# A change to a kernel

A Trainium2 kernel in raw Bass. Each change is traced through the code before it is run; then its result is given, and at the end why.

## The inputs

From the reference program:

~~~python
kernel_name = 'mk_xattn_ffn_d4_seqx_r4_f731e7'
~~~

The reference program's inputs, by name, type and shape:

~~~text
x: float32 [2, 1024, 256]
ctx_1024: float32 [2, 64, 256]
itok_BxS_8_8191: int32 [2, 1024]
itok_BxS2_1_8191: int32 [2, 64]
mask_BxSxS2_if1: int32 [2, 1024, 64]
L0_xattn_w_cq: float32 [256]
L0_xattn_b_cq: float32 []
L0_xattn_w_c: float32 [256]
L0_xattn_b_c: float32 []
L0_xattn_w_q: float32 [256]
L0_xattn_b_q: float32 []
L0_xattn_W_l: float32 [256, 1024]
L0_xattn_b_l: float32 [256]
L0_ffn_wqkv: float32 [2, 256, 1536]
L0_ffn_q_scale: float32 [2, 64]
L0_ffn_k_scale: float32 [2, 64]
L0_ffn_wo: float32 [2, 512, 256]
L0_ffn_ln_g: float32 [2, 256]
L0_ffn_ln_b: float32 [2, 256]
L0_ffn_w1: float32 [2, 256, 1364]
L0_ffn_b1: float32 [2, 1364]
L0_ffn_w2: float32 [2, 682, 256]
L0_ffn_b2: float32 [2, 256]
L1_ffn_w_router: float32 [8, 256]
L1_ffn_w_gate: float32 [512, 256]
L1_ffn_w_down: float32 [8, 256, 512]
L2_xattn_w_q: float32 [256, 256]
L2_xattn_b_q: float32 [256]
L2_xattn_w_k: float32 [256, 256]
L2_xattn_b_k: float32 [256]
L2_xattn_w_v: float32 [256, 256]
L2_xattn_b_v: float32 [256]
L2_xattn_w_o: float32 [256, 256]
L2_xattn_b_o: float32 [256]
L2_ffn_clip_x: float32 [1]
L2_ffn_clip_down: float32 [1]
L2_ffn_w_gate: float32 [704, 256]
L2_ffn_w_up: float32 [704, 256]
L2_ffn_w_down: float32 [256, 704]
L3_xattn_W_q: float32 [256, 256]
L3_xattn_W_k: float32 [256, 256]
L3_xattn_W_v: float32 [256, 256]
L3_xattn_W_o: float32 [256, 256]
L3_ffn_gate_w: float32 [256, 8]
L3_ffn_w1: float32 [8, 256, 512]
L3_ffn_w2: float32 [8, 512, 256]
~~~

## The kernel

This version passes the check below. Parts that the changes do not touch are left out, as marked.

~~~python
from contextlib import ExitStack
import numpy as np
import concourse.bass as bass
from concourse import mybir
ALU = mybir.AluOpType
ACT = mybir.ActivationFunctionType
AX = mybir.AxisListType
F32 = mybir.dt.float32
BF16 = mybir.dt.bfloat16
I32 = mybir.dt.int32
U32 = mybir.dt.uint32
P = 128
# ... lines 13 to 20 left out
class Signal:
    def __init__(self, sem):
        self.sem, self.base, self.per = sem, LIFT, 0
# ... lines 24 to 26 left out
    def at(self, turn, k=1):
        return turn * self.per + (self.base + k)
    def before(self, turn, k=1):
        return turn * self.per + (self.base + k - self.per)
    def close(self, turns=1):
        self.base += self.per * turns
class Chain:
    def __init__(self, sem):
        self.sem = sem
    def begin(self, engine):
        self.engine, self.n = engine, 0
# ... lines 38 to 46 left out
def memory(e, ctx, stage):
    return lambda name, shape, dt=F32: ctx.enter_context(e.nc.sbuf_tensor(f"{stage}_{name}", shape, dt))
# ... lines 49 to 52 left out
class Signals:
    def __init__(self, new):
# ... lines 55 to 57 left out
        self.c_ready = new("c_ready")
# ... lines 59 to 111 left out
        self.row_copied = new("row_copied")
# ... lines 113 to 136 left out
        self.up_w_ready = new("up_w_ready")
# ... lines 138 to 140 left out
def build(nc, dram, out):
    with ExitStack() as ctx:
        def sem(name):
            return ctx.enter_context(nc.semaphore(name))
# ... lines 145 to 197 left out
def end(turns, *signals):
    for n in signals:
        n.close(turns)
# ... lines 201 to 260 left out
def pipeline(engine, order, turns, width, item, first, step, cuts=None, wait=None, depth=3):
    ahead = -(-(depth - 1) // width)
    def turn(at, left):
        order.begin(engine)
        for n in range(width):
            step(item(at, n), *(item(at + (n + m) // width, (n + m) % width) if (n + m) // width <= left else None
                                for m in range(1, depth)))
    cuts = cuts or [0, turns - ahead]
    for n, (start, stop) in enumerate(zip(cuts[:-1], cuts[1:])):
        if wait:
            wait(n)
        if n == 0:
            with engine.Fori(0, 1) as at:
                order.begin(engine)
                first(*(item(at + m // width, m % width) for m in range(depth - 1)))
        with engine.Fori(start, stop) as at:
            turn(at, ahead)
    for left in reversed(range(ahead)):
        with engine.Fori(turns - 1 - left, turns - left) as at:
            turn(at, left)
def turns_of_tiles(engine, order, first, step, depth=3):
    pipeline(engine, order, TILES, 1, lambda it, n: it, first, step, depth=depth)
def tiles(engine, order, first, step, depth=3):
    pipeline(engine, order, TILES, BATCH, Tile, first, step, depth=depth)
class Ahead:
    def __init__(self, e, stage, given):
        self.given, self.loaded, self.all = given, e.dma_sem(f"{stage}_loaded"), 16 * len(given)
def load_ahead(e, sp, *stages):
    for ahead in stages:
        for to, of in ahead.given:
# ... lines 291 to 686 left out
    for at, first, n in ((0, 0, FULL), (FULL, HID, FULL), (2 * FULL, FULL, LAST), (2 * FULL + GATES_AT, HID + FULL, LAST)):
        sp.dma_start(w1[:, :, at:at + n], of[..., first:first + n].rearrange("l p c n -> (l p) c n")).then_inc(loaded, 16)
LAYERS = 2
HALF = TILES // 2
# ... lines 691 to 697 left out
def l0_ffn(e, ffn):
    nc, s, d, ps = e.nc, e.s, e.dram, e.psum
    dve, act, pool = (e.chain[n] for n in ("dve", "act", "pool"))
    with ExitStack() as ctx:
# ... lines 702 to 737 left out
        turns = LAYERS * HALF
# ... lines 739 to 1261 left out
        end(turns, *four, s.scores_psum, s.probs_ready, s.probsT_psum, s.bias_ready, s.pT_act, s.pT_dve, s.hid_psum, s.gate_ready, s.ff_ready)
        end(HALF, s.ln_var, s.ln_rstd)
def load(e, sp, *pairs):
    for to, of in pairs:
# ... lines 1266 to 1400 left out
EXPERTS = 8
MOE_HID = 512
# ... lines 1403 to 1406 left out
WIDTH = 3
CAPACITY_TILES = -(-CAPACITY // P)
DROPPING_TILES = EXPERTS * CAPACITY_TILES
KEEPING_TILES = (BATCH * SEQ * CHOICES + EXPERTS * (P - 1)) // P
assert DROPPING_TILES % WIDTH == 0 and KEEPING_TILES % WIDTH == 0 and CAPACITY_TILES == WIDTH
MAX_TILES = max(DROPPING_TILES, KEEPING_TILES)
# ... lines 1413 to 1415 left out
    at = np.cumsum([0] + [len(r) for r in rows])
    return np.concatenate(rows), [slice(int(a), int(b)) for a, b in zip(at[:-1], at[1:])]
class Moe(Ahead):
    def __init__(self, e, ctx, stage, router, *weights):
        sb = memory(e, ctx, stage + "_in")
# ... lines 1421 to 1426 left out
        super().__init__(e, stage, [(self.router[:, :, 0:EXPERTS], router), (self.number, "expert_number"), (self.const, "expert_constants"),
                                    (self.p_col, "p_col"), (self.tri32, "tri")] + [(w, of) for w, (_, _, of) in zip(self.weights, weights)])
PAIRS = ALL_TILES // 2
class Plan:
    def __init__(self, e, ctx, stage, n_tiles, row_width):
        sb = memory(e, ctx, stage)
        self.c_all = sb("c_all", [P, ALL_TILES, D])
        self.weights = sb("weights", [P, ITEMS])
        self.token = sb("token", [P, n_tiles], U32)
        self.to_pair = sb("to_pair", [P, n_tiles], U32)
        self.rows = sb("rows", [P, n_tiles, row_width])
        self.expert_of = sb("expert_of", [P, n_tiles], I32)
        self.table = e.nc.dram_tensor(f"{stage}_table", (ALL_TILES * P, row_width), F32).ap()
        self.pairs = e.nc.dram_tensor(f"{stage}_pairs", (P * ITEMS, D), F32).ap()
        self.in_pairs = self.pairs.rearrange("(p i) d -> p i d", i=ITEMS)
        self.table_kept = e.dma_sem(f"{stage}_table_kept")
        self.cleared = e.dma_sem(f"{stage}_cleared")
def route(e, ctx, stage, given, plan, n_tiles, w_gate=None, spare=None):
    nc, s, ps = e.nc, e.s, e.ps
    dve = e.chain["dve"]
    sb = memory(e, ctx, stage)
# ... lines 1448 to 1452 left out
    c_all, weights, rows = plan.c_all, plan.weights, plan.rows
# ... lines 1454 to 1478 left out
    above = sb("above", [P, ITEMS, n_tiles + 1])
    in_tile = sb("in_tile", [P, ITEMS, n_tiles], BF16)
    high = sb("high", [P, ITEMS])
    low = sb("low", [P, ITEMS])
    place = sb("place", [P, ITEMS, 3, n_tiles], BF16)
    of_slot = sb("of_slot", [P, 3, n_tiles])
    empty = sb("empty", [P, n_tiles])
    pair_f = sb("pair_f", [P, n_tiles])
    if not dropping:
# ... lines 1488 to 1490 left out
        past = sb("past", [P, n_tiles, E8])
        expert_f = sb("expert_f", [P, n_tiles])
    LOGITS, SUMS, PLACES, HIDDEN = 2, 3, 4, 5
    HBANKS = 3
    table_rows = plan.table.rearrange("(t p) d -> p t d", p=P)
    begin(ALL_TILES, s.c_ready, s.hidden_psum, s.hidden_ready)
    begin(PAIRS, s.cT_psum, s.cT_ready)
    begin(1, s.ones_set, s.logits_psum, s.max_ready, s.probs_ready, s.routed, s.sums_psum, s.in_tile_ready, s.choice_placed, s.placed, s.prep_psum)
    with nc.Block() as block:
        @block.sync
        def _(sp):
            if dropping:
                sp.wait_ge(s.ones_set.sem, s.ones_set.at(0))
                for g in range(GROUPS):
                    sp.dma_start(plan.in_pairs[:, g * ITEMS // GROUPS:(g + 1) * ITEMS // GROUPS, :],
                                 rows[:, ALL_TILES:ALL_TILES + ITEMS // (2 * GROUPS), :].rearrange("p t (a d) -> p (t a) d", d=D))\
                      .then_inc(plan.cleared, 16)
                for g in range(PAIRS):
                    sp.wait_ge(s.hidden_ready.sem, s.hidden_ready.at(0, 2 * g + 2))
                    sp.dma_start(table_rows[:, 2 * g:2 * g + 2, :], rows[:, 2 * g:2 * g + 2, :]).then_inc(plan.table_kept, 16)
            else:
                for g in range(PAIRS):
                    sp.wait_ge(s.c_ready.sem, s.c_ready.at(0, 2 * g + 2))
                    sp.dma_start(table_rows[:, 2 * g:2 * g + 2, :], c_all[:, 2 * g:2 * g + 2, :]).then_inc(plan.table_kept, 16)
        @block.gpsimd
        def _(p):
# ... lines 1517 to 1521 left out
            p.tensor_tensor(place[:, :, 2, :], in_tile[:], const[:, of_choice].unsqueeze(2).broadcast_to((P, ITEMS, n_tiles)), ALU.mult)\
             .then_inc(s.choice_placed.sem, 1)
        @block.tensor
        def _(pe):
# ... lines 1526 to 1548 left out
            for g in range(1, PAIRS):
                transposes(g)
                logits(g - 1)
            logits(PAIRS - 1).then_inc(s.logits_psum.sem, 1)
# ... lines 1553 to 1563 left out
            for i in range(ITEMS):
                mm = pe.matmul(ps[PLACES][:, 0:3 * n_tiles], in_row[:, i, :], place[:, i, :, :].rearrange("p c n -> p (c n)"),
# ... lines 1566 to 1568 left out
        def _(act_):
            for g in range(PAIRS):
# ... lines 1571 to 1580 left out
        def _(v):
# ... lines 1582 to 1602 left out
                dve.link(v.tensor_reduce(top[:, c, :], values[:, c, :, :], AX.X, ALU.max))
                dve.link(v.tensor_tensor(equal[:], values[:, c, :, :], by_expert(top[:, c, :]), ALU.is_equal))
                dve.link(v.tensor_tensor(equal[:], equal[:], numbers, ALU.mult))
                dve.link(v.tensor_reduce(index[:], equal[:], AX.X, ALU.min))
                dve.link(v.tensor_tensor(hots[:, :, c, :], numbers, by_expert(index[:]), ALU.is_equal))
                if c == 0:
                    dve.link(v.scalar_tensor_tensor(values[:, 1, :, :], hots[:, :, 0, :], MASKED, values[:, 0, :, :], ALU.mult, ALU.add))
            v.tensor_tensor(chosen[:], hots[:, :, 0, :], hots[:, :, 1, :], ALU.add).then_inc(s.routed.sem, 1)
            if dropping:
                v.wait_ge(s.routed.sem, s.routed.at(0))
                dve.link(v.tensor_tensor(comb[:], values[:, 0, :, :], chosen[:], ALU.mult))
            else:
                v.tensor_tensor(pair[:, 1, :], top[:, 1, :], top[:, 0, :], ALU.subtract).then_inc(s.max_ready.sem, 1)
                v.wait_ge(s.probs_ready.sem, s.probs_ready.at(0))
                dve.link(v.tensor_scalar(den[:], pair[:, 1, :], 1.0, None, ALU.add))
                dve.link(v.reciprocal(pair[:, 0, :], den[:]))
                dve.link(v.tensor_tensor(pair[:, 1, :], pair[:, 1, :], pair[:, 0, :], ALU.mult))
                dve.link(v.tensor_tensor(comb[:], hots[:, :, 0, :], by_expert(pair[:, 0, :]), ALU.mult))
                dve.link(v.tensor_tensor(equal[:], hots[:, :, 1, :], by_expert(pair[:, 1, :]), ALU.mult))
                dve.link(v.tensor_tensor(comb[:], comb[:], equal[:], ALU.add))
            v.wait_ge(s.sums_psum.sem, s.sums_psum.at(0))
            dve.link(v.tensor_copy(flat(scan[:, 0, :, :]), ps[SUMS][:, n8:2 * n8]))
            step, at = 1, 0
            while step < ALL_TILES:
                v.tensor_copy(scan[:, 1 - at, 0:step, :], scan[:, at, 0:step, :])
                dve.link(v.tensor_tensor(scan[:, 1 - at, step:, :], scan[:, at, step:, :], scan[:, at, 0:ALL_TILES - step, :], ALU.add))
                step, at = 2 * step, 1 - at
            count = scan[:, at, ALL_TILES - 1, :]
            dve.link(v.tensor_tensor(flat(rank[:]), flat(scan[:, at, :, :]), ps[SUMS][:, n8:2 * n8], ALU.subtract))
            dve.link(v.tensor_tensor(flat(rank[:]), ps[SUMS][:, 0:n8], flat(rank[:]), ALU.add))
            by_item = lambda a: a.unsqueeze(2).broadcast_to((P, ALL_TILES, CHOICES, E8))
            if dropping:
                dve.link(v.scalar_tensor_tensor(comb[:], rank[:], float(CAPACITY), comb[:], ALU.is_le, ALU.mult))
                dve.link(v.tensor_reduce(weight[:], comb[:], AX.X, ALU.add))
                dve.link(v.tensor_scalar(weight[:], weight[:], 1e-6, None, ALU.add))
                dve.link(v.reciprocal(weight[:], weight[:]))
                dve.link(v.tensor_tensor(comb[:], comb[:], weight[:].unsqueeze(2).broadcast_to((P, ALL_TILES, E8)), ALU.mult))
                dve.link(v.tensor_tensor(scan[:, 0, :, :], rank[:], const[:, of_base].unsqueeze(1).broadcast_to((P, ALL_TILES, E8)), ALU.add))
                dve.link(v.scalar_tensor_tensor(rank[:], rank[:], float(CAPACITY), scan[:, 0, :, :], ALU.is_le, ALU.mult))
            else:
                dve.link(v.tensor_tensor(filled[:], count.unsqueeze(2).broadcast_to((P, E8, ALL_TILES)),
                                         const[:, of_p][:, 0:ALL_TILES].unsqueeze(1).broadcast_to((P, E8, ALL_TILES)), ALU.is_gt))
                dve.link(v.tensor_reduce(base[:], filled[:], AX.X, ALU.add))
                dve.link(v.tensor_copy(ends[:, 0, :], base[:]))
                step, at = 1, 0
                while step < E8:
                    v.tensor_copy(ends[:, 1 - at, 0:step], ends[:, at, 0:step])
                    dve.link(v.tensor_tensor(ends[:, 1 - at, step:], ends[:, at, step:], ends[:, at, 0:E8 - step], ALU.add))
                    step, at = 2 * step, 1 - at
                dve.link(v.tensor_tensor(base[:], ends[:, at, :], base[:], ALU.subtract))
                dve.link(v.tensor_scalar(base[:], base[:], float(P), None, ALU.mult))
                dve.link(v.tensor_tensor(rank[:], rank[:], base[:].unsqueeze(1).broadcast_to((P, ALL_TILES, E8)), ALU.add))
                dve.link(v.tensor_scalar(ends[:, 1 - at, :], ends[:, at, :], float(P), None, ALU.mult))
                dve.link(v.tensor_tensor(past[:], const[:, of_p][:, 0:n_tiles].unsqueeze(2).broadcast_to((P, n_tiles, E8)),
                                         ends[:, 1 - at, :].unsqueeze(1).broadcast_to((P, n_tiles, E8)), ALU.is_ge))
                dve.link(v.tensor_reduce(expert_f[:], past[:], AX.X, ALU.add))
                v.tensor_scalar(plan.expert_of[:], expert_f[:], float(E8 - 1), None, ALU.min)
            dve.link(v.tensor_tensor(prod[:], hots[:], by_item(rank[:]), ALU.mult))
            dve.link(v.tensor_reduce(slot[:].rearrange("p (t c) -> p t c", c=CHOICES), prod[:], AX.X, ALU.add))
            dve.link(v.tensor_tensor(above[:], slot[:].unsqueeze(2).broadcast_to((P, ITEMS, n_tiles + 1)),
                                     const[:, of_p][:, 0:n_tiles + 1].unsqueeze(1).broadcast_to((P, ITEMS, n_tiles + 1)), ALU.is_gt))
            v.tensor_tensor(in_tile[:], above[:, :, 0:n_tiles], above[:, :, 1:], ALU.subtract).then_inc(s.in_tile_ready.sem, 1)
            dve.link(v.tensor_reduce(high[:], above[:], AX.X, ALU.add))
            dve.link(v.tensor_scalar(high[:], high[:], -float(P), float(P - 1), ALU.mult, ALU.add))
            dve.link(v.tensor_tensor(low[:], slot[:], high[:], ALU.add))
            v.tensor_tensor(in_row[:], low[:].unsqueeze(2).broadcast_to((P, ITEMS, P)),
                            const[:, to_p].unsqueeze(1).broadcast_to((P, ITEMS, P)), ALU.is_equal)
            v.tensor_scalar(place[:, :, 0, :], in_tile[:], p_col[:], None, ALU.mult)
            v.tensor_tensor(place[:, :, 1, :], in_tile[:], const[:, of_item].unsqueeze(2).broadcast_to((P, ITEMS, n_tiles)), ALU.mult)\
             .then_inc(s.placed.sem, 1)
            dve.link(v.tensor_tensor(prod[:], hots[:], by_item(comb[:]), ALU.mult))
            v.tensor_reduce(weights[:].rearrange("p (t c) -> p t c", c=CHOICES), prod[:], AX.X, ALU.add)
            v.wait_ge(s.prep_psum.sem, s.prep_psum.at(0))
            dve.link(v.tensor_copy(flat(of_slot[:]), ps[PLACES][:, 0:3 * n_tiles]))
            v.scalar_tensor_tensor(plan.token[:], of_slot[:, 1, :], float(P), of_slot[:, 0, :], ALU.mult, ALU.add)
            v.tensor_scalar(empty[:], of_slot[:, 2, :], 0.0, 2.0 * P * ITEMS, ALU.is_equal, ALU.mult)
            dve.link(v.scalar_tensor_tensor(pair_f[:], of_slot[:, 0, :], float(ITEMS), of_slot[:, 2, :], ALU.mult, ALU.add))
            dve.link(v.scalar_tensor_tensor(pair_f[:], of_slot[:, 1, :], float(CHOICES), pair_f[:], ALU.mult, ALU.add))
            v.scalar_tensor_tensor(plan.to_pair[:], pair_f[:], -1.0, empty[:], ALU.add, ALU.max)
    end(1, s.c_ready, s.cT_psum, s.cT_ready, s.ones_set, s.logits_psum, s.probs_ready, s.routed, s.sums_psum, s.in_tile_ready, s.choice_placed,
# ... lines 1683 to 1689 stand in the diff
QMAX = 127.0
MAGIC = 1.5 * 2.0 ** 23
LOW, HIGH = MAGIC - QMAX - 1.0, MAGIC + QMAX
PIECES = 6
GU_PIECES = 4
class L2Ffn:
    def __init__(self, e, ctx):
        sb = memory(e, ctx, "l2_ffn_kept")
        self.matrices = sb("matrices", [P, DCH * 2 * QI + QCH * D], BF16)
        self.w_guT = self.matrices[:, 0:DCH * 2 * QI].rearrange("p (c n i) -> p c n i", c=DCH, n=2)
        self.w_dT = self.matrices[:, DCH * 2 * QI:].rearrange("p (j d) -> p j d", j=QCH)
        self.gu_scale = sb("gu_scale", [P, 2 * QCH])
        self.d_row = sb("d_row", [P, D])
        self.sig = sb("sig", [P, 2])
        self.magic = sb("magic", [P, 1])
        self.less_magic = sb("less_magic", [P, 1])
class L2Weights(Ahead):
    def __init__(self, e, ctx):
        sb = memory(e, ctx, "l2_ffn_raw")
        self.w_gu = sb("w_gu", [P, 2 * QCH, D])
        self.w_d = sb("w_d", [P, DCH, QI])
        self.clips = sb("clips", [P, 2])
        super().__init__(e, "l2_ffn", ((self.w_gu, "L2_gu"), (self.w_d, "L2_d"), (self.clips, "L2_clips")))
class Quantiser:
    BANK = 6
    def __init__(self, e, ctx, ffn, raw):
        sb = memory(e, ctx, "l2_ffn_weights")
        self.e, self.ffn, self.raw = e, ffn, raw
        self.q_gu = sb("q_gu", [P, 2 * QCH, D], BF16)
        self.q_d = sb("q_d", [P, DCH, QI], BF16)
        self.inv = sb("inv", [P, 2 * QCH + DCH])
        self.d_scale = sb("d_scale", [P, DCH])
        self.diag = sb("diag", [P, DCH, P])
    def begin(self):
        s = self.e.s
        begin(1, s.probs_ready, s.ones_set, s.inv_ready, s.scaled, s.clipped, s.prep_ready, s.prep_psum, s.up_w_ready)
    def end(self):
        s = self.e.s
        end(1, s.probs_ready, s.ones_set, s.inv_ready)
        end(PIECES, s.scaled, s.clipped, s.prep_ready, s.prep_psum, s.up_w_ready)
    def of_piece(self, k, gu, d):
        if k < GU_PIECES:
            own = slice(k * 2 * QCH // GU_PIECES, (k + 1) * 2 * QCH // GU_PIECES)
            return gu[:, own, :]
        return d[:, k - GU_PIECES:k - GU_PIECES + 1, :]
    def constants(self, p):
        p.memset(self.ffn.less_magic[:], -MAGIC)
        p.memset(self.ffn.magic[:], MAGIC).then_inc(self.e.s.ones_set.sem, 1)
    def scales(self, v, dve):
        s, ffn, raw, inv = self.e.s, self.ffn, self.raw, self.inv
        dve.link(v.memset(inv[:], 1.0))
        v.wait_ge(raw.loaded, raw.all)
        v.tensor_reduce(ffn.gu_scale[:], raw.w_gu[:], AX.X, ALU.max, apply_absolute_value=True)
        dve.link(v.tensor_reduce(self.d_scale[:], raw.w_d[:], AX.X, ALU.max, apply_absolute_value=True))
        v.tensor_scalar(ffn.gu_scale[:], ffn.gu_scale[:], 1.0 / QMAX, None, ALU.mult)
        dve.link(v.tensor_scalar(self.d_scale[:], self.d_scale[:], 1.0 / QMAX, None, ALU.mult))
        for n in range(2):
            v.reciprocal(inv[:, n * QCH:n * QCH + QCH - 1], ffn.gu_scale[:, n * QCH:n * QCH + QCH - 1])
            last = slice(n * QCH + QCH - 1, (n + 1) * QCH)
            v.reciprocal(inv[0:QW[-1], last], ffn.gu_scale[0:QW[-1], last])
        v.reciprocal(inv[:, 2 * QCH:], self.d_scale[:]).then_inc(s.inv_ready.sem, 1)
        for ch in range(DCH):
            v.tensor_scalar(self.diag[:, ch, :], self.e.ident[:], self.d_scale[:, ch:ch + 1], None, ALU.mult)
        v.wait_ge(s.probs_ready.sem, s.probs_ready.at(0))
        dve.link(v.tensor_scalar(ffn.sig[:], ffn.sig[:], 1.0, None, ALU.add))
        dve.link(v.reciprocal(ffn.sig[:], ffn.sig[:]))
        v.tensor_scalar(ffn.sig[:], ffn.sig[:], 1.0 / QMAX, None, ALU.mult)
    def sigmoid(self, act_):
        e, s = self.e, self.e.s
        act_.wait_ge(self.raw.loaded, self.raw.all)
        e.nc.scalar.activation(self.ffn.sig[:], self.raw.clips[:], ACT.Exp, scale=-1.0).then_inc(s.probs_ready.sem, 1)
    def scale(self, act_, k):
        e, s, raw = self.e, self.e.s, self.raw
        if k == 0:
            act_.wait_ge(s.inv_ready.sem, s.inv_ready.at(0))
            act_.wait_ge(s.ones_set.sem, s.ones_set.at(0))
        of = self.of_piece(k, raw.w_gu, raw.w_d)
        first = k * 2 * QCH // GU_PIECES if k < GU_PIECES else 2 * QCH + k - GU_PIECES
        for j in range(of.shape[1]):
            sc = e.nc.scalar.activation(of[:, j, :], of[:, j, :], ACT.Identity, scale=self.inv[:, first + j:first + j + 1], bias=self.ffn.magic[:, 0:1])
# ... lines 1770 to 1772 left out
        of = self.of_piece(k, self.raw.w_gu, self.raw.w_d)
# ... lines 1774 to 1811 left out
def shared_hidden_experts(e, ctx, stage, plan, w_down, quantiser):
    nc, s, ps = e.nc, e.s, e.ps
    n_tiles, rows, pairs = DROPPING_TILES, plan.rows, plan.pairs
    hT = memory(e, ctx, stage)("hT", [P, 2, MCH, P])
    gathered = [e.dma_sem(f"{stage}_gathered{t}") for t in range(n_tiles)]
    scattered = e.dma_sem(f"{stage}_scattered")
    OUT = 3
    SCALED_FROM, CLIPPED_FROM, TURNED_FROM = 1, 4, 11
    dve = e.chain["dve"]
    begin(1, s.rowT_psum, s.rowT_ready, s.down_psum, s.y_copied)
    quantiser.begin()
    with nc.Block() as block:
        @block.gpsimd
        def _(p):
            quantiser.constants(p)
            def gather(t):
                p.indirect_dma_start(rows[:, t, :], None, plan.table, bass.IndirectOffsetOnAxis(ap=plan.token[:, t:t + 1], axis=0))\
                 .then_inc(gathered[t], 16)
            p.wait_ge(plan.table_kept, 16 * PAIRS)
            p.wait_ge(plan.cleared, 16 * GROUPS)
            for t in range(HIDDEN_AHEAD):
                gather(t)
            for t in range(n_tiles):
                if t + HIDDEN_AHEAD < n_tiles:
                    gather(t + HIDDEN_AHEAD)
                p.wait_ge(s.y_copied.sem, s.y_copied.at(t))
                p.indirect_dma_start(pairs, bass.IndirectOffsetOnAxis(ap=plan.to_pair[:, t:t + 1], axis=0), rows[:, t, 0:D], None,
                                     bounds_check=P * ITEMS - 1, oob_is_err=False).then_inc(scattered, 16)
            p.wait_ge(scattered, 16 * n_tiles)
        @block.tensor
        def _(pe):
            def transposes(t):
                pe.wait_ge(gathered[t], 16)
                pe.wait_ge(s.rowT_ready.sem, s.rowT_ready.at(t - 3))
                for f in range(MCH):
                    mm = pe.transpose(ps[t % 3][:, f * P:(f + 1) * P], rows[:, t, f * P:(f + 1) * P], e.ident[:])
                mm.then_inc(s.rowT_psum.sem, 1)
            def down_product(t):
                pe.wait_ge(s.rowT_ready.sem, s.rowT_ready.at(t))
                pe.wait_ge(s.y_copied.sem, s.y_copied.at(t - 3))
                for f in range(MCH):
                    mm = pe.matmul(ps[OUT + t % 3][:, 0:D], hT[:, t % 2, f, :], w_down[:, f, t // CAPACITY_TILES, :], start=f == 0, stop=f == MCH - 1)
                mm.then_inc(s.down_psum.sem, 1)
            transposes(0)
            for t in range(n_tiles):
                if t + 1 < n_tiles:
                    transposes(t + 1)
                down_product(t)
                if TURNED_FROM <= t < TURNED_FROM + PIECES:
                    quantiser.turn(pe, t - TURNED_FROM)
        @block.vector
        def _(v):
            dve.begin(v)
            quantiser.scales(v, dve)
            for t in range(n_tiles):
                v.wait_ge(s.rowT_psum.sem, s.rowT_psum.at(t))
                v.wait_ge(s.down_psum.sem, s.down_psum.at(t - 2))
                v.tensor_copy(flat(hT[:, t % 2, :, :]), ps[t % 3]).then_inc(s.rowT_ready.sem, 1)
                if CLIPPED_FROM <= t < CLIPPED_FROM + PIECES:
                    quantiser.clip(v, t - CLIPPED_FROM)
                if TURNED_FROM + 1 <= t < TURNED_FROM + 1 + PIECES:
                    quantiser.take(v, t - TURNED_FROM - 1)
        @block.scalar
        def _(act_):
            quantiser.sigmoid(act_)
            for t in range(n_tiles):
                act_.wait_ge(s.down_psum.sem, s.down_psum.at(t))
                nc.scalar.copy(rows[:, t, 0:D], ps[OUT + t % 3][:, 0:D]).then_inc(s.y_copied.sem, 1)
                if SCALED_FROM <= t < SCALED_FROM + PIECES:
                    quantiser.scale(act_, t - SCALED_FROM)
                if CLIPPED_FROM <= t < CLIPPED_FROM + PIECES:
                    quantiser.round(act_, t - CLIPPED_FROM)
    end(n_tiles, s.rowT_psum, s.rowT_ready, s.down_psum, s.y_copied)
    quantiser.end()
class Slots:
    def __init__(self, turn, j):
        self.turn, self.j, self.k = turn, j, j + 1
def own_experts(e, ctx, stage, plan, n_tiles, up_weight, down_weight):
    nc, s, ps = e.nc, e.s, e.ps
    dve = e.chain["dve"]
    sb = memory(e, ctx, stage)
    turns = n_tiles // WIDTH
    c_all, rows, pairs, expert_of, token, to_pair = plan.c_all, plan.rows, plan.pairs, plan.expert_of, plan.token, plan.to_pair
    row = sb("row", [P, WIDTH, D])
    rowT = sb("rowT", [P, WIDTH, DCH, P])
    upT = sb("upT", [P, WIDTH, MCH, P])
# ... lines 1898 to 1908 stand in the diff
        return engine.value_load(expert_of[0:1, bass.ds(m.turn * WIDTH + m.j, 1)], min_val=0, max_val=EXPERTS - 1)
    with nc.Block() as block:
# ... lines 1911 to 1934 stand in the diff
            def row_transposed(m):
                pe.wait_ge(s.row_copied.sem, s.row_copied.at(m.turn, m.k))
                pe.wait_ge(s.rowT_ready.sem, s.rowT_ready.at(m.turn, m.k - 1))
                for ch in range(DCH):
                    mm = pe.transpose(ps[6][:, ch * P:(ch + 1) * P], row[:, m.j, ch * P:(ch + 1) * P], e.ident[:])
                mm.then_inc(s.rowT_psum.sem, 1)
            def up_product(m):
                pe.wait_ge(s.upT_ready.sem, s.upT_ready.at(m.turn, m.k - WIDTH))
                pe.wait_ge(s.rowT_ready.sem, s.rowT_ready.at(m.turn, m.k))
                pe.wait_ge(s.up_w_ready.sem, s.up_w_ready.at(m.turn, m.k))
                for f in range(MCH):
                    for ch in range(DCH):
                        at = ch * MOE_HID + f * P
                        mm = pe.matmul(ps[m.j][:, f * P:(f + 1) * P], up_w[:, m.j, at:at + P], rowT[:, m.j, ch, :], start=(f, ch) == (0, 0), stop=ch == DCH - 1,
                                       skip_group_check=True)
                mm.then_inc(s.up_psum.sem, 1)
            def down_product(m):
                x = expert(pe, m)
                pe.wait_ge(s.y_copied.sem, s.y_copied.at(m.turn, m.k - WIDTH))
                pe.wait_ge(s.upT_ready.sem, s.upT_ready.at(m.turn, m.k))
                for f in range(MCH):
                    mm = pe.matmul(ps[3 + m.j][:, 0:D], upT[:, m.j, f, :], down_weight(x, f), start=f == 0, stop=f == MCH - 1)
                mm.then_inc(s.down_psum.sem, 1)
            def first(new, after):
                row_transposed(new)
                row_transposed(after)
                up_product(new)
            def step(now, new, after):
                if new:
                    up_product(new)
                if after:
                    row_transposed(after)
                down_product(now)
            pipeline(pe, e.chain["pe"], turns, WIDTH, Slots, first, step)
        @block.scalar
        def _(act_):
            def copy_rowT(m):
                act_.wait_ge(s.rowT_psum.sem, s.rowT_psum.at(m.turn, m.k))
                act_.wait_ge(s.up_psum.sem, s.up_psum.at(m.turn, m.k - WIDTH))
                nc.scalar.copy(flat(rowT[:, m.j, :, :]), ps[6][:, 0:D]).then_inc(s.rowT_ready.sem, 1)
            def silu(m):
                act_.wait_ge(s.up_psum.sem, s.up_psum.at(m.turn, m.k))
                act_.wait_ge(s.down_psum.sem, s.down_psum.at(m.turn, m.k - WIDTH))
                nc.scalar.activation(flat(upT[:, m.j, :, :]), ps[m.j], ACT.Silu).then_inc(s.upT_ready.sem, 1)
            def copy_y(m):
                act_.wait_ge(s.down_psum.sem, s.down_psum.at(m.turn, m.k))
                act_.wait_ge(s.y_free.sem, s.y_free.at(m.turn, m.k - WIDTH))
                nc.scalar.copy(y[:, m.j, :], ps[3 + m.j][:, 0:D]).then_inc(s.y_copied.sem, 1)
            def first(new, after):
                copy_rowT(new)
                copy_rowT(after)
                silu(new)
            def step(now, new, after):
                if new:
                    silu(new)
                if after:
                    copy_rowT(after)
                copy_y(now)
            pipeline(act_, e.chain["act"], turns, WIDTH, Slots, first, step)
        @block.vector
# ... lines 1995 to 2000 stand in the diff
                v.wait_ge(s.up_psum.sem, s.up_psum.at(m.turn, m.k - WIDTH))
                v.tensor_copy(up_w[:, m.j, :], up_weight(x)).then_inc(s.up_w_ready.sem, 1)
            def first(new, after):
                copy_weights(new)
                copy_weights(after)
                copy_row(new)
                copy_row(after)
            def step(now, new, after):
# ... lines 2009 to 2017 stand in the diff
    dve = e.chain["dve"]
    returned = [e.dma_sem(f"{stage}_returned{t}") for t in range(TILES)]
    begin(1, s.x_done)
    if with_stats:
        begin(1, s.ln_var, s.ln_rstd)
    by_batch = lambda a: a.rearrange("p (b t) d -> p b t d", b=BATCH)
    with nc.Block() as block:
        @block.sync
        def _(sp):
            for t in range(TILES):
                sp.dma_start(back.rearrange("p (b t c) d -> p b t (c d)", b=BATCH, c=CHOICES)[:, :, t, :],
                             plan.in_pairs.rearrange("p (b t c) d -> p b t (c d)", b=BATCH, c=CHOICES)[:, :, t, :]).then_inc(returned[t], 16)
            if not with_stats:
                for t in range(TILES):
                    sp.wait_ge(s.x_done.sem, s.x_done.at(t))
                    sp.dma_start(by_batch(e.out)[:, :, t, :], by_batch(e.x[:])[:, :, t, :]).then_inc(e.stored, 16)
                sp.wait_ge(e.stored, TILES * 16)
        @block.gpsimd
        def _(p):
            if with_stats:
                for t in range(TILES):
                    p.wait_ge(s.ln_var.sem, s.ln_var.at(t))
                    p.tensor_tensor(e.rstd[:, t::TILES], e.mean_var[:, t::TILES, 1], e.neg_half[:, 0:BATCH], ALU.pow).then_inc(s.ln_rstd.sem, 1)
        @block.vector
        def _(v):
            dve.begin(v)
            for t in range(TILES):
                v.wait_ge(returned[t], 16)
                for c in range(CHOICES):
                    for b in range(BATCH):
                        i = (t + b * TILES) * CHOICES + c
                        add = v.scalar_tensor_tensor(tile_of(e.x, t, b), back[:, i, :], plan.weights[:, i:i + 1], tile_of(e.x, t, b), ALU.mult, ALU.add)
                    if c < CHOICES - 1:
                        dve.link(add)
                add.then_inc(s.x_done.sem, 1)
                if with_stats:
                    v.wait_ge(s.x_done.sem, s.x_done.at(t))
                    for b in range(BATCH):
                        bn = v.bn_stats(e.bn[:, b, :], tile_of(e.x, t, b))
                    dve.link(bn)
                    for b in range(BATCH):
                        mv = v.bn_aggr(e.mean_var[:, t + b * TILES, :], e.bn[:, b, :])
                    dve.link(mv)
                    v.tensor_tensor(e.mean_var[:, t::TILES, :], e.mean_var[:, t::TILES, :],
                                    e.zero_eps[:].unsqueeze(1).broadcast_to((P, BATCH, 2)), ALU.add).then_inc(s.ln_var.sem, 1)
    end(TILES, s.x_done)
    if with_stats:
        end(TILES, s.ln_var, s.ln_rstd)
def l1_ffn_ahead(e, ctx):
    return Moe(e, ctx, "l1_ffn", "L1_router", ("gate", [P, DCH, MOE_HID], "L1_gate"), ("down", [P, MCH, EXPERTS, D], "L1_down"))
def l1_ffn(e, given, ffn, raw):
    w_gate, w_down = given.weights
    with ExitStack() as ctx:
        plan = Plan(e, ctx, "l1_plan", DROPPING_TILES, MOE_HID)
        with ExitStack() as early:
            route(e, early, "l1_route", given, plan, DROPPING_TILES, w_gate)
        with ExitStack() as early:
            shared_hidden_experts(e, early, "l1_experts", plan, w_down, Quantiser(e, early, ffn, raw))
        back = plan.rows[:, 0:ITEMS // 2, :].rearrange("p t (a d) -> p (t a) d", d=D)
        experts_return(e, "l1_experts", plan, back, True)
PARTS = 3
XH, XD = 16, 16
class Xattn(Ahead):
    def __init__(self, e, ctx, name, biased, before=None):
        sb = memory(e, ctx, name + "in")
        names = ("wk", "wv", "wq", "wo")
        self.own_head = before.own_head if before else sb("own_head", [P, XH // 2])
        self.matrices = before.matrices if before else [sb(n, [P, DCH, D]) for n in names]
        self.wk, self.wv, self.wq, self.wo = self.matrices
        given = [(self.own_head, "own_head")] + [(w, name + n) for w, n in zip(self.matrices, names)]
        if biased:
            self.bq = sb("bq", [P, DCH])
            self.bk = sb("bk", [P, DCH])
            self.bv = sb("bv", [P, D])
            self.bo = sb("bo", [P, D])
            given += [(self.bq, name + "bq"), (self.bk, name + "bk"), (self.bv, name + "bv"), (self.bo, name + "bo")]
        else:
            self.slopes = sb("slopes", [BATCH * XH, 1])
            self.key_pos = sb("key_pos", [BATCH * XH, CTX], I32)
            self.query_pos = sb("query_pos", [ALL_TILES, P], I32)
# ... lines 2098 to 2406 left out
def l2_ffn(e, ffn, *following):
# ... lines 2408 to 2410 left out
    with ExitStack() as ctx:
# ... lines 2412 to 2456 left out
        def pairs(engine, order, first, step):
            pipeline(engine, order, TILES // 2, 2, Pair, first, step)
# ... lines 2459 to 2576 left out
        def quarters(engine, order, first, step):
            pipeline(engine, order, ALL_TILES // FOUR, FOUR, Quarter, first, step, depth=4)
# ... lines 2579 to 2650 left out
def l3_ffn(e, given, spare):
    w1, w2 = given.weights
    with ExitStack() as ctx:
        plan = Plan(e, ctx, "l3_plan", KEEPING_TILES, D)
        with ExitStack() as early:
            route(e, early, "l3_route", given, plan, KEEPING_TILES, spare=spare)
        with ExitStack() as early:
            own_experts(e, early, "l3_experts", plan, KEEPING_TILES, lambda x: w1[:, bass.ds(x, 1), :, :].rearrange("p x c n -> p (x c n)"),
                        lambda x, f: w2[:, bass.ds(x, 1), f, :].rearrange("p x n -> p (x n)"))
        experts_return(e, "l3_experts", plan, plan.rows[:, 0:ITEMS, :], False)
# ... lines 2661 to 2702 left out
    own, before, none = np.where(k <= q, 0, MASKED), np.where(k >= q, 0, MASKED), np.full((P, P), MASKED)
# ... lines 2704 to 2746 left out
~~~

## The check

Each version is built for the chip and then run in the instruction-level simulator with its race detector on. The run must end, and the outputs must be finite and agree with the reference within bounds. A version can fail by a data race, a semaphore race, a deadlock, NaN or inf, wrong values, a read of memory that it has not written, or a refusal by the build. The simulator fills memory that was never written with NaN and refuses most reads of bytes that still belong to an earlier tile.

## Change 1, to the kernel above

~~~diff
--- before.py
+++ after.py
@@ -1683,7 +1683,7 @@
         s.placed, s.prep_psum, s.max_ready)
     if dropping:
         end(1, s.hidden_psum, s.hidden_ready)
-HIDDEN_AHEAD = DROPPING_TILES
+HIDDEN_AHEAD = 8
 QI = 704
 QCH = -(-QI // P)
 QW = [min(P, QI - j * P) for j in range(QCH)]
@@ -1898,11 +1898,8 @@
     y = sb("y", [P, WIDTH, D])
     per = DCH * MOE_HID // D
     up_w = c_all[:, 0:WIDTH * per, :].rearrange("p (j a) d -> p j (a d)", j=WIDTH)
-    gathered = [e.dma_sem(f"{stage}_gathered{g}") for g in range(3)]
+    gathered = [e.dma_sem(f"{stage}_gathered{j}") for j in range(WIDTH)]
     scattered = [e.dma_sem(f"{stage}_scattered{j}") for j in range(WIDTH)]
-    cuts = [0, 1, turns * 9 // 16, turns - 1]
-    until = [WIDTH * (c + 1) for c in cuts]
-    until[0] = 0
     three = (s.row_copied, s.rowT_psum, s.rowT_ready, s.up_psum, s.upT_ready, s.down_psum, s.y_copied, s.up_w_ready, s.y_free)
     begin(WIDTH, *three)
     def expert(engine, m):
@@ -1911,24 +1908,29 @@
         @block.gpsimd
         def _(p):
             def gather(t):
-                g = 0 if t < until[1] else 1 if t < until[2] else 2
                 p.indirect_dma_start(rows[:, t, :], None, plan.table, bass.IndirectOffsetOnAxis(ap=token[:, t:t + 1], axis=0))\
-                 .then_inc(gathered[g], 16)
+                 .then_inc(gathered[t % WIDTH], 16)
+            def gather_behind(t):
+                turn, j = divmod(t, WIDTH)
+                if t + WIDTH < n_tiles:
+                    p.wait_ge(s.row_copied.sem, s.row_copied.at(turn, j + 1))
+                    gather(t + WIDTH)
             def landed(t):
                 p.wait_ge(scattered[t % WIDTH], 16 * (t // WIDTH + 1))
                 p.sem_inc(s.y_free.sem, 1)
             p.wait_ge(plan.table_kept, 16 * PAIRS)
-            for t in range(until[2]):
+            for t in range(WIDTH):
                 gather(t)
+            for t in range(2):
+                gather_behind(t)
             for t in range(n_tiles):
                 turn, j = divmod(t, WIDTH)
+                gather_behind(t + 2)
                 p.wait_ge(s.y_copied.sem, s.y_copied.at(turn, j + 1))
                 p.indirect_dma_start(pairs, bass.IndirectOffsetOnAxis(ap=to_pair[:, t:t + 1], axis=0), y[:, j, :], None,
                                      bounds_check=P * ITEMS - 1, oob_is_err=False).then_inc(scattered[j], 16)
                 if t:
                     landed(t - 1)
-                if until[2] + t < n_tiles:
-                    gather(until[2] + t)
             landed(n_tiles - 1)
         @block.tensor
         def _(pe):
@@ -1995,6 +1997,7 @@
         def _(v):
             def copy_row(m):
                 v.wait_ge(s.rowT_psum.sem, s.rowT_psum.at(m.turn, m.k - WIDTH))
+                v.wait_ge(gathered[m.j], m.turn * 16 + 16)
                 v.tensor_copy(row[:, m.j, :], flat(rows[:, bass.ds(m.turn * WIDTH + m.j, 1), :])).then_inc(s.row_copied.sem, 1)
             def copy_weights(m):
                 x = expert(v, m)
@@ -2009,9 +2012,8 @@
                 if after:
                     copy_row(after)
                     copy_weights(after)
-            def wait_rows(g):
-                v.wait_ge(gathered[g], 16 * (until[g + 1] - until[g]))
-            pipeline(v, dve, turns, WIDTH, Slots, first, step, cuts, wait_rows)
+            v.wait_ge(plan.table_kept, 16 * PAIRS)
+            pipeline(v, dve, turns, WIDTH, Slots, first, step)
     end(turns, *three)
 def experts_return(e, stage, plan, back, with_stats):
     nc, s = e.nc, e.s
~~~

### Trace

1. The diff, hunk by hunk.
 - `HIDDEN_AHEAD` goes from `DROPPING_TILES` (8 × 3 = 24) to 8. It sets the gather depth in `shared_hidden_experts` and touches `rows`, `gathered[t]`.
 - In `own_experts`, `gathered` stays three DMA semaphores but is indexed by slot `j`; `cuts` and `until` go.
 - The gpsimd block issues gathers 0..2, then `gather_behind(0)`, `gather_behind(1)`, then `gather_behind(t + 2)` at the head of each trip. It waits on `row_copied` and increments `gathered[t % WIDTH]`. The bulk gather and the trailing gather go.
 - `copy_row` gains `v.wait_ge(gathered[m.j], m.turn * 16 + 16)`.
 - `wait_rows` goes. The vector block gains `v.wait_ge(plan.table_kept, 16 * PAIRS)`, and `pipeline` runs with default cuts and no `wait`.

2. `HIDDEN_AHEAD = 8`, n_tiles = 24. Before the loop tiles 0..7 are gathered. Trip 0 gathers 8, trip 15 gathers 23, and trips 16..23 gather none because `t + HIDDEN_AHEAD < n_tiles` fails. Every tile gets one gather into its own `rows[:, t, :]`, with its own semaphore `gathered[t]` rising to 16 once.
 Could a late gather overwrite something live? The writers and readers of `rows[:, t]` are the gather, `pe.transpose` after `gathered[t]`, the scalar copy into `rows[:, t, 0:D]` after `down_psum` of t, and the scatter after `y_copied` of t. None touches tile t + 8 before its gather. The old contents are read by the table and clearing DMAs, and both are waited for by `plan.table_kept` and `plan.cleared` before the first gather.

3. Deadlock in that block: gather(t + 8) is issued after the wait for `y_copied` of t − 1 only. `y_copied` of t − 1 needs tensor work whose program order includes `transposes(t)`, which needs `gathered[t]`, issued at trip t − 8 or in the prologue. With t = 8: gather 8 is issued in trip 0, before any `y_copied` wait. The quantiser's waits do not name `gathered`. No cycle.

4. Gather coverage in `own_experts`, WIDTH 3. `gather(t)` for 0, 1, 2; `gather_behind(0)` gives 3, `gather_behind(1)` gives 4, trip 0 gives 5, trip t gives t + 5. `if t + WIDTH < n_tiles` stops it: trip n_tiles − 6 gives n_tiles − 1, and in the last trip `gather_behind(n_tiles + 1)` does nothing, not even the wait. Each tile is gathered once. `n_tiles` divides by 3 by the assert.

5. Values on `gathered[j]`. Tile t = 3·turn + j raises it from 16·turn to 16·(turn + 1). `copy_row` for turn 0 waits 16, turn 1 waits 32, the last turn waits 16·turns.
 Could increments of two gathers mix? The Trainium skill's DMA page warns that two DMAs in flight on one semaphore can satisfy a wait early. Here gather(t + 3) follows `p.wait_ge(s.row_copied.sem, s.row_copied.at(turn, j + 1))`. That increment rides on the `tensor_copy` of tile t, which itself waited for `gathered[j]` at 16·(turn + 1). So one gather is in flight per semaphore, and each wait is met by exactly one DMA's full count. This closes both the semaphore race and a premature read.

6. `row_copied.at(turn, j + 1)` equals turn·3 + base + j + 1. The vector engine increments once per copy in order 0, 1, 2, 3..., so the value identifies tile t uniquely. Its `per` is set by `begin(WIDTH, *three)` and `row_copied` is in `three`. The new waiter uses the same form as the existing `y_copied` wait on this engine.

7. Default cuts: depth 3, width 3 gives ahead = −(−2 // 3) = 1, so cuts = [0, turns − 1], followed by one Fori for the last turn. `first` still runs once in `Fori(0, 1)`. The covered turns match the old cuts, which also ran from 0 to turns − 1. In the prologue and steps `m.turn` is `at` or `at + 1`, so `m.turn * 16 + 16` has the same linear form as `at()`, already used as a wait value.

8. What did the removed `wait_rows(0)` carry besides rows? It ran before `first`, and its gathers came after the gpsimd wait on `table_kept`. `copy_weights(0)` writes `up_w`, which is `c_all[:, 0:WIDTH * per, :]`, and in the keeping case the table DMAs read `c_all`. With the gather wait now only in `copy_row`, which comes after two `copy_weights` calls, is this write unordered against those reads? The added `v.wait_ge(plan.table_kept, 16 * PAIRS)` precedes `pipeline`. The count is PAIRS DMAs of 16 each, so the full total means all reads are done. Ordered.

9. Deadlock across engines. At trip t gpsimd first waits for `row_copied` of t + 2, having already done `landed` through t − 2.
 - Trip 0: `copy_row(2)` belongs to vector step 0; it needs `gathered[2]` ≥ 16 (issued) and `rowT_psum` of −1 (free). Met.
 - Trip 1: tile 3 needs gather 3 (issued before the loop), `rowT_psum` of 0, and the preceding `copy_weights(2)` with `up_psum` of −1. Met from tile 0's transpose.
 - Middle, t = 10: tile 12 needs gather 12 (issued in trip 7), `rowT_psum` of 9, and `copy_weights(11)` before it needs `up_psum` of 8. The tensor engine reaches transpose 9 in its step 7, after down product 6, which needs `y_copied` of 3. `up_product(8)` needs `rowT_ready` of 8, made in scalar step 6 after `copy_y(5)`, which needs `y_free` of 2. gpsimd has landed through 8. Met.
 - Last: the guard drops the wait.
 Thus `row_copied` of t + 2 needs `y_free` up to about t − 8 while t − 2 is supplied. No cycle.

10. Overlap of a gather with vector reads of `rows`. `copy_row` reads tile 3·turn + j through `bass.ds`, while gathers in flight write other tile indices. Tiles never share bytes, as `rows` has n_tiles of them. `experts_return` overwrites `rows[:, 0:ITEMS]` after the block, when every gather has been consumed by a `copy_row` wait and every scatter by `landed`.

11. Leftovers. `until` and `cuts` have no other use in the printed `own_experts`. No buffer grows. Semaphore count is unchanged, three `gathered` and WIDTH `scattered`. The code of `begin`, `dma_sem` and `bass.ds` lowering is left out, and their use here repeats forms already present.

12. Weighing: no fault stands. The riskiest new access is the first `copy_weights` write into `c_all` under the table DMAs, closed by the added `table_kept` wait; next is the slot-shared `gathered[j]`, closed by the `row_copied` wait before each re-issue. The forecast is that the version passes.

Verdict before the run: it passes the check (chance of passing: 91 in 100).

### Result

The version passed the check. It also gave the right result on a Trainium2 chip.

## Why change 1 passed

A near version failed with a data race:

~~~text
RaceCondition: Single-core race (core 0)
WRITE(l3_plan_c_all) without proper synchronization with prior op READ(l3_plan_c_all) that updates l3_plan_table_kept to 16, but this WRITE only waited on l3_plan_table_kept >= 0. The prior op is SDMA packets on HWDGE queue of SP (qSPDynamicHW) engines 0,1,2,3,4,5,6,7,8,9,10,11,12,13,14,15 (#104 on engine 0).
Prior Instruction I-13152 :  SP DMACopy wait:S[c_ready]>=98 out=[dt.float32@l3_plan_table_set:[[256, 128], [32768, 2], [1, 256]]] in=[dt.float32@l3_plan_c_all_set:[[4096, 128], [256, 2], [1, 256]]] queue=qSPDynamicHW mode=Copy oob_is_err=True cce_op=AluOpType.bypass single_packet=False ant_dge_precooked=True  update:S[l3_plan_table_kept]+=16
[cut]
~~~

From that version to this one:

~~~diff
--- before.py
+++ after.py
@@ -2013,4 +2013,5 @@
                     copy_row(after)
                     copy_weights(after)
+            v.wait_ge(plan.table_kept, 16 * PAIRS)
             pipeline(v, dve, turns, WIDTH, Slots, first, step)
     end(turns, *three)
~~~

The place easiest to break is `copy_weights` in `own_experts`. Its `tensor_copy` writes `up_w`, a view of `c_all[:, 0:WIDTH * per, :]`, while in the keeping case SP's DMAs still read `c_all` into `table_rows`.

Before the change, `wait_rows(0)` ran ahead of `first`. It waited for gathers issued only after gpsimd's `p.wait_ge(plan.table_kept, 16 * PAIRS)`, so it ordered the vector engine behind the table reads as well. The change moves the gather wait into `copy_row`, and `first` calls `copy_weights` twice before any `copy_row`. The added `v.wait_ge(plan.table_kept, 16 * PAIRS)` restores the order.

The near version lacks only that line. Its message gives a WRITE of `l3_plan_c_all` that "only waited on l3_plan_table_kept >= 0" against the read by I-13152, which brings the semaphore to 16. The part shown does not name the writer; in `own_experts`, only `copy_weights` writes `c_all`, through `up_w`.

The rule comes from the code and the message, and the DMA page agrees: only the full completion count shows that a DMA has finished. The full count here is 16 for each of PAIRS DMAs.

The reused `gathered[j]` holds because `gather_behind` waits for `row_copied` of tile t before it issues gather t + 3.

The trace in hindsight. The forecast was right, and step 8 decided it: it asked what `wait_rows(0)` had protected, found the two `copy_weights` calls before `copy_row`, and closed on the added wait. The near run confirms that this wait is needed.

One step is false in a detail. Step 3 says gather(t + 8) comes "after the wait for `y_copied` of t − 1 only"; it also follows the waits on `plan.table_kept` and `plan.cleared`. Its conclusion stands.

Step 3's remark on the quantiser's waits rests partly on left-out lines, since the bodies of `clip`, `turn`, `take` and `round` are not printed. The pass settles in the simulator its doubt about a deadlock, and step 5's about `gathered`.

To carry over. When a bulk wait is replaced by per-item waits, list every buffer that the old wait ordered indirectly, and check that the first write to each on that engine, such as the one into the `up_w` alias of `c_all`, still follows a wait for its earlier readers.
